# Two-layer graph kernel: reordered layer-0 engine schedule, column split in pieces, and DMA staging of layer-1 projection inputs

A Trainium2 kernel in raw Bass, reviewed for correctness before it was run.

## The reference

~~~python
import numpy as np
import jax
import jax.numpy as jnp
def _softmax(x, axis=-1):
    return jax.nn.softmax(x, axis=axis)
def _gelu(x):
    return jax.nn.gelu(x, approximate=True)
def _silu(x):
    return jax.nn.silu(x)
def _sigmoid(x):
    return jax.nn.sigmoid(x)
def _layernorm(x, axis=-1, eps=1e-5):
    m = jnp.mean(x, axis=axis, keepdims=True)
    v = jnp.var(x, axis=axis, keepdims=True)
    return (x - m) / jnp.sqrt(v + eps)
def _scatter_add(tgt, idx, src, axis=0):
    return tgt.at[idx].add(src)
def _segment_sum(src, seg, n):
    return jax.ops.segment_sum(src, seg, n)
kernel_name = 'mk_adj_preln_d2_adj_128_79e8d4'
def setup_inputs(seed: int = 0):
    np.random.seed(seed)
    _w = jnp.asarray
    def _rec_inputs():
        import jax
        import jax.numpy as jnp
        _gk = jax.random.key(seed)
        x = -0.0005207 + 1.001 * jax.random.normal(jax.random.fold_in(_gk, 1), (8192, 128), jnp.float32)
        _w = (1.0 + jnp.arange(8192, dtype=jnp.float32)) ** -0.5
        _w = _w / _w.mean()
        _pij = jnp.clip(0.00390625 * _w[:, None] * _w[None, :], 0.0, 1.0)
        _a = jax.random.uniform(jax.random.fold_in(_gk, 2), (8192, 8192)) < _pij
        _a = jnp.logical_or(_a, jnp.eye(8192, dtype=bool))
        _af = _a.astype(jnp.float32)
        _af = _af * jax.random.uniform(jax.random.fold_in(_gk, 3), (8192, 8192), jnp.float32, 0.05, 1)
        adj = _af
        return x, adj
    x, adj = _rec_inputs()
    def _L0_gnn_setup():
        import jax, jax.numpy as jnp
        import numpy as np
        N = 16384
        IN_DIM = 128
        OUT_DIM = 128
        def _message(X, A, W):
            deg = jnp.sum(A, axis=1, keepdims=True)
            A_norm = A / jnp.where(deg > 0, deg, 1.0)
            return A_norm @ X @ W
        key = jax.random.key(seed)
        k1, k2, k3, k4 = jax.random.split(key, 4)
        X = jax.random.normal(k1, (N, IN_DIM), dtype=jnp.float32)
        A = jax.random.uniform(k2, (N, N), dtype=jnp.float32)
        W_in = jax.random.normal(k3, (IN_DIM, OUT_DIM), dtype=jnp.float32) / np.sqrt(IN_DIM)
        W_out = jax.random.normal(k4, (IN_DIM, OUT_DIM), dtype=jnp.float32) / np.sqrt(IN_DIM)
        return {'X': X, 'A': A, 'W_in': W_in, 'W_out': W_out}
    _L0_gnn_all = _L0_gnn_setup()
    _L0_gnn_in = {k: v for k, v in _L0_gnn_all.items() if k in ('W_in', 'W_out', )}
    del _L0_gnn_all
    def _L1_gnn_setup():
        import jax, jax.numpy as jnp
        import numpy as np
        NEG = -9000000000000000.0
        ALPHA = 0.2
        key = jax.random.key(seed)
        k1, k2, k3, k4, k5 = jax.random.split(key, 5)
        N, F_in, F_out = (8192, 128, 128)
        x = jax.random.normal(k1, (N, F_in), dtype=jnp.float32)
        adj = jax.random.randint(k2, (N, N), 0, 2).astype(jnp.float32)
        W = jax.random.normal(k3, (F_in, F_out), dtype=jnp.float32) * (1.0 / np.sqrt(F_in))
        a1 = jax.random.normal(k4, (F_out,), dtype=jnp.float32) * (1.0 / np.sqrt(2 * F_out))
        a2 = jax.random.normal(k5, (F_out,), dtype=jnp.float32) * (1.0 / np.sqrt(2 * F_out))
        a_bias = jnp.zeros((1,), dtype=jnp.float32)
        return {'x': x, 'adj': adj, 'W': W, 'a1': a1, 'a2': a2, 'a_bias': a_bias}
    _L1_gnn_all = _L1_gnn_setup()
    _L1_gnn_in = {k: v for k, v in _L1_gnn_all.items() if k in ('W', 'a1', 'a2', 'a_bias', )}
    del _L1_gnn_all
    return {
        "x": x,
        "adj": adj,
        "L0_gnn_W_in": _L0_gnn_in["W_in"],
        "L0_gnn_W_out": _L0_gnn_in["W_out"],
        "L1_gnn_W": _L1_gnn_in["W"],
        "L1_gnn_a1": _L1_gnn_in["a1"],
        "L1_gnn_a2": _L1_gnn_in["a2"],
        "L1_gnn_a_bias": _L1_gnn_in["a_bias"],
    }
def reference(x, adj, L0_gnn_W_in, L0_gnn_W_out, L1_gnn_W, L1_gnn_a1, L1_gnn_a2, L1_gnn_a_bias):
    import jax
    import jax.numpy as jnp
    def _L0_gnn_ref(X, A, W_in, W_out):
        import jax, jax.numpy as jnp
        import numpy as np
        N = 16384
        IN_DIM = 128
        OUT_DIM = 128
        def _message(X, A, W):
            deg = jnp.sum(A, axis=1, keepdims=True)
            A_norm = A / jnp.where(deg > 0, deg, 1.0)
            return A_norm @ X @ W
        X_in = _message(X, A, W_in)
        X_out = _message(X, A.T, W_out)
        return X_in + X_out
    def _L1_gnn_ref(x, adj, W, a1, a2, a_bias):
        import jax, jax.numpy as jnp
        import numpy as np
        NEG = -9000000000000000.0
        ALPHA = 0.2
        h = x @ W
        s1 = h @ a1
        s2 = h @ a2
        e = jax.nn.leaky_relu(s1[:, None] + s2[None, :] + a_bias[0], negative_slope=ALPHA)
        e = jnp.where(adj > 0, e, NEG)
        attention = jax.nn.softmax(e, axis=1)
        return attention @ h
    h = jnp.maximum(_layernorm(x, axis=-1), 0.0)
    x = x + _L0_gnn_ref(h, adj, L0_gnn_W_in, L0_gnn_W_out)
    h = jnp.maximum(_layernorm(x, axis=-1), 0.0)
    x = x + _L1_gnn_ref(h, adj, L1_gnn_W, L1_gnn_a1, L1_gnn_a2, L1_gnn_a_bias)
    return x
_drawn_inputs = setup_inputs
def setup_inputs(seed=0):
    import zlib
    import numpy as np
    out = dict(_drawn_inputs(seed))
    spreads = {}
    factors = {}
    for name, (base, spread) in spreads.items():
        noise = np.random.default_rng([zlib.crc32(name.encode()), seed]).standard_normal(out[name].shape)
        drawn = base * np.exp(spread * noise) if base else spread * noise
        out[name] = jnp.asarray(drawn.astype(out[name].dtype))
    for name, factor in factors.items():
        out[name] = (out[name] * factor).astype(out[name].dtype)
    return out
~~~

## The kernel before

This version passed the check below.

Parts that the change does not touch are left out, as marked.

~~~python
from contextlib import ExitStack
import concourse.bass as bass
from concourse import mybir
F32 = mybir.dt.float32
F32R = mybir.dt.float32r
U8 = mybir.dt.uint8
ALU = mybir.AluOpType
ACT = mybir.ActivationFunctionType
AX_X = mybir.AxisListType.X
P = 128
EPS = 1e-5
SLOPE = 0.2
CAP = float(2.0 ** 90)
def graph_layers(nc, x, adj, w_in, w_out, w_att, a1, a2, a_bias, out):
    N, D = x.shape
    assert D == P
    NT = N // P
    IT = 4
    ROWS = IT * P
    IB = N // ROWS
    JT = 8
    COLS = JT * P
    CB = N // COLS
    STEPS = CB * IB
    SUB = JT // 2
    LNT = 8
# ... lines 27 to 29 left out
    mask_dram = nc.dram_tensor("mask_scratch", (IB, P, NT, ROWS), U8, kind="Internal").ap()
    out_rows = out.rearrange("(b t p) d -> b p t d", t=IT, p=P)
    with ExitStack() as whole:
        def keep(name, shape, dt=F32):
            return whole.enter_context(nc.sbuf_tensor(name, shape, dt))
# ... lines 35 to 44 left out
        newton = keep("newton", [P, 2, LNT])
        rstd = keep("rstd", [P, 2, LNT])
        shift = keep("shift", [P, 2, LNT])
        waits_done = whole.enter_context(nc.semaphore("waits_done"))
        def wait_alone(eng, sem, value):
            eng.wait_ge(sem, value)
            eng.sem_inc(waits_done, 1)
        STATS_CHAIN, FACTORS_CHAIN = 1, 5
# ... lines 53 to 75 left out
        with ExitStack() as ctx:
            def sb(name, shape, dt=F32):
                return ctx.enter_context(nc.sbuf_tensor(name, shape, dt))
            def sem(name):
                return ctx.enter_context(nc.semaphore(name))
            h0 = sb("h0", [P, N])
            a_tile = sb("a_tile", [P, 2, IT, COLS])
            lie_hi = sb("lie_hi", [P, 2, COLS], F32R)
            lie_lo = sb("lie_lo", [P, 2, COLS], F32R)
            turn_hi = sb("turn_hi", [P, 2, 2, ROWS], F32R)
            turn_lo = sb("turn_lo", [P, 2, 2, ROWS], F32R)
            mask = sb("mask", [P, 2, JT, ROWS], U8)
            rowh_hi = sb("rowh_hi", [P, 2, ROWS], F32R)
            rowh_lo = sb("rowh_lo", [P, 2, ROWS], F32R)
            colh_hi = sb("colh_hi", [P, COLS], F32R)
            colh_lo = sb("colh_lo", [P, COLS], F32R)
            turned = ctx.enter_context(nc.psum_tensor("turned", [P, 2, 2, ROWS], F32))
            acc_in = ctx.enter_context(nc.psum_tensor("acc_in", [P, 2, ROWS], F32))
            acc_out = ctx.enter_context(nc.psum_tensor("acc_out", [P, 2, COLS // 2], F32))
            TURN_SLOTS = LIE_SLOTS = ACC_SLOTS = 2
            LIE_CREDIT = 2 * SUB
            MASK_CREDIT = 16
            x_loaded = [sem(f"x_loaded{c}") for c in range(CB)]
            a_loaded = [sem(f"a_loaded{i}") for i in range(2)]
            mask_stored = [sem(f"mask_stored{i}") for i in range(2)]
            ident_zero = sem("ident_zero")
            ident_ready = sem("ident_ready")
            eps_ready = sem("eps_ready")
            sum_cleared = sem("sum_cleared")
            ln_chain = sem("ln_chain")
            stats_ready = sem("stats_ready")
            sqrt_done = sem("sqrt_done")
            factors_ready = sem("factors_ready")
            h0_ready = sem("h0_ready")
            rowh_hi_done = sem("rowh_hi_done")
            rowh_ready = sem("rowh_ready")
            colh_hi_done = sem("colh_hi_done")
            colh_ready = sem("colh_ready")
            turned_done = sem("turned_done")
            turn_hi_done = sem("turn_hi_done")
            turn_ready = sem("turn_ready")
            turn_used = sem("turn_used")
            mask_done = sem("mask_done")
            lie_hi_done = sem("lie_hi_done")
            lie_ready = sem("lie_ready")
            lie_used = sem("lie_used")
            in_added = sem("in_added")
            out_saved = sem("out_saved")
            block = ctx.enter_context(nc.Block("layer0"))
            @block.sync
            def _(sp):
                def load(b, c, par):
                    sp.dma_start(a_tile[:, par, :, :], adj_v[b, c]).then_inc(a_loaded[par], 16)
                def store_mask(n, b, c, par):
                    wait_alone(sp, mask_done, TURN_SLOTS + SUB * (n + 1))
                    sp.dma_start(mask_dram[b, :, bass.ds(c * JT, JT), :], mask[:, par, :, :]) \
                        .then_inc(mask_stored[par], 16)
                load(0, 0, 0)
                load(1, 0, 1)
                with sp.Fori(1, STEPS // 2) as g:
                    for par in range(2):
                        n = 2 * g + par
                        sp.wait_ge(turned_done, SUB * (n - 1))
                        wait_alone(sp, lie_ready, SUB * (n - 1))
                        load(n & (IB - 1), n // IB, par)
                        store_mask(n - 2, (n - 2) & (IB - 1), (n - 2) // IB, par)
                for par in range(2):
                    store_mask(STEPS - 2 + par, IB - 2 + par, CB - 1, par)
                for par in range(2):
                    sp.wait_ge(mask_stored[par], MASK_CREDIT + 16 * (STEPS // 2))
            @block.tensor
            def _(pe):
                def turn(n, u, par):
                    m = SUB * n + u
                    pe.wait_ge(turn_ready, m + 1)
                    for k in range(2):
                        for t in range(IT):
                            ins = pe.transpose(turned[:, u % 2, k, bass.ts(t, P)],
                                               a_tile[:, par, t, bass.ts(2 * u + k, P)], ident[:, :])
                    ins.then_inc(turned_done, 1)
                def lying_product(n, u, par, first):
                    pe.wait_ge(lie_ready, SUB * n + u + 1)
                    hi, lo = (h[:, par, bass.ts(u, P)] for h in (rowh_hi, rowh_lo))
                    s = u % 2
                    for i, (h, a) in enumerate(((hi, lie_hi), (hi, lie_lo), (lo, lie_hi))):
                        for half in range(2):
                            ins = pe.matmul(acc_out[:, half, :], h, a[:, s, bass.ts(half, COLS // 2)],
                                            start=(first and u == 0 and i == 0), stop=(i == 2),
                                            skip_group_check=True)
                    ins.then_inc(lie_used, 1)
                def turned_product(n, u, par):
                    pe.wait_ge(turn_ready, TURN_SLOTS + SUB * n + u + 1)
                    s = u % 2
                    for k in range(2):
                        hi, lo = (h[:, bass.ts(2 * u + k, P)] for h in (colh_hi, colh_lo))
                        for i, (h, a) in enumerate(((hi, turn_hi), (hi, turn_lo), (lo, turn_hi))):
                            ins = pe.matmul(acc_in[:, par, :], h, a[:, s, k, :],
                                            start=(u == 0 and k == 0 and i == 0),
                                            stop=(u == SUB - 1 and k == 1 and i == 2))
                    ins.then_inc(turn_used, 1)
                def pair(c, p, first):
                    for par in range(2):
                        n = IB * c + 2 * p + par
                        new = first and par == 0
                        pe.wait_ge(a_loaded[par], 16 * ((IB // 2) * c + p + 1))
                        turn(n, 0, par)
                        turn(n, 1, par)
                        for u in range(SUB):
                            if u == 0:
                                pe.wait_ge(rowh_ready, n + 1)
                                if new:
                                    pe.wait_ge(out_saved, c + 1)
                            lying_product(n, u, par, new)
                            if u == 0:
                                pe.wait_ge(in_added, n + 1)
                                if new:
                                    pe.wait_ge(colh_ready, c + 1)
                            turned_product(n, u, par)
                            if u + 2 < SUB:
                                turn(n, u + 2, par)
                pe.wait_ge(ident_ready, 1)
                with pe.Fori(0, CB) as c:
                    pair(c, 0, True)
                    with pe.Fori(1, IB // 2) as p:
                        pair(c, p, False)
            @block.scalar
            def _(act):
                for c in range(CB):
                    act.dma_start(out_sum[:, bass.ts(c, LNT * P)].rearrange("p (t d) -> p t d", d=P),
                                  x_rows[c]).then_inc(x_loaded[c], 16)
                def layer_norm(c):
                    act.wait_ge(stats_ready, c + 1)
                    nc.scalar.activation(std[:, 0, :], moments[:, 0, :, 1], ACT.Sqrt, bias=eps[:, 0:1]) \
                        .then_inc(sqrt_done, 1)
                    act.wait_ge(factors_ready, c + 1)
                    for t in range(LNT):
                        at = bass.ds((c * LNT + t) * P, P)
                        ins = nc.scalar.activation(h0[:, at], out_sum[:, at], ACT.Relu,
                                                   bias=shift[:, 0, t:t + 1], scale=rstd[:, 0, t:t + 1])
                    ins.then_inc(h0_ready, 1)
                def pair(c, p):
                    for par in range(2):
                        n = IB * c + 2 * p + par
                        b = 2 * p + par
                        act.wait_ge(a_loaded[par], 16 * ((IB // 2) * c + p + 1))
                        for u in range(SUB):
                            m = SUB * n + u
                            s = u % 2
                            act.wait_ge(lie_used, m + LIE_CREDIT - LIE_SLOTS + 1)
                            nc.scalar.activation(lie_hi[:, s, :], a_tile[:, par, u, :], ACT.Copy,
                                                 accum_out=row_parts[:, b * IT + u, bass.ds(c, 1)]) \
                                .then_inc(lie_hi_done, 1)
                            act.wait_ge(turned_done, m + 1)
                            act.wait_ge(turn_used, m + 1)
                            act.wait_ge(mask_done, m + 1)
                            for k in range(2):
                                ins = nc.scalar.activation(
                                    turn_hi[:, s, k, :], turned[:, s, k, :], ACT.Copy,
                                    accum_out=col_parts[:, c * JT + 2 * u + k, bass.ds(b, 1)])
                            ins.then_inc(turn_hi_done, 1)
                def save_out(c):
                    act.wait_ge(lie_used, LIE_CREDIT + SUB * IB * (c + 1))
                    nc.scalar.copy(out_sum[:, bass.ts(c, COLS)], acc_out[:, :, :].rearrange("p a b -> p (a b)")) \
                        .then_inc(out_saved, 1)
                act.wait_ge(eps_ready, 1)
                layer_norm(0)
                with act.Fori(0, CB - 1) as p:
                    pair(0, p)
                    layer_norm(p + 1)
                pair(0, CB - 1)
                save_out(0)
                with act.Fori(1, CB) as c:
                    with act.Fori(0, IB // 2) as p:
                        pair(c, p)
                    save_out(c)
            @block.vector
            def _(dve):
                dve.memset(eps[:, :], EPS).then_inc(eps_ready, 1)
                dve.sem_inc(turn_ready, TURN_SLOTS)
                dve.sem_inc(in_added, ACC_SLOTS)
                def layer_norm(c):
                    before = (STATS_CHAIN + FACTORS_CHAIN) * c
                    norm_stats(dve, LNT, 0, lambda t: out_sum[:, bass.ds((c * LNT + t) * P, P)],
                               ln_chain, before, stats_ready)
                    dve.wait_ge(sqrt_done, c + 1)
                    norm_factors(dve, LNT, 0, ln_chain, before + STATS_CHAIN, factors_ready)
                def add_in(n, b, par):
                    dve.wait_ge(turn_used, TURN_SLOTS + SUB * (n + 1))
                    rows = in_sum[:, bass.ts(b, ROWS)]
                    dve.tensor_tensor(rows, acc_in[:, par, :], rows, ALU.add).then_inc(in_added, 1)
                def pair(c, p, first=False):
                    for par in range(2):
                        n = IB * c + 2 * p + par
                        for u in range(SUB):
                            m = SUB * n + u
                            s = u % 2
                            dve.wait_ge(lie_hi_done, m + 1)
                            dve.tensor_tensor(lie_lo[:, s, :], a_tile[:, par, u, :],
                                              lie_hi[:, s, :].bitcast(F32), ALU.subtract).then_inc(lie_ready, 1)
                            dve.wait_ge(turn_hi_done, m + 1)
                            dve.tensor_tensor(turn_lo[:, s, :, :].rearrange("p a b -> p (a b)"),
                                              turned[:, s, :, :].rearrange("p a b -> p (a b)"),
                                              turn_hi[:, s, :, :].rearrange("p a b -> p (a b)").bitcast(F32),
                                              ALU.subtract).then_inc(turn_ready, 1)
                            if u == 0:
                                dve.wait_ge(mask_stored[par], MASK_CREDIT + 16 * ((IB // 2) * c + p))
                            dve.tensor_scalar(mask[:, par, 2 * u:2 * u + 2, :].rearrange("p a b -> p (a b)"),
                                              turn_hi[:, s, :, :].rearrange("p a b -> p (a b)").bitcast(F32),
                                              0.0, None, ALU.is_gt).then_inc(mask_done, 1)
                            if u == 1 and not (first and par == 0):
                                add_in(n - 1, (2 * p + par + IB - 1) & (IB - 1), 1 - par)
                dve.wait_ge(x_loaded[0], 16)
                layer_norm(0)
                dve.wait_ge(sum_cleared, 1)
                pair(0, 0, first=True)
                for c in range(1, CB):
                    dve.wait_ge(x_loaded[c], 16)
                layer_norm(1)
                with dve.Fori(1, CB - 1) as p:
                    pair(0, p)
                    wait_alone(dve, h0_ready, p + 1)
                    layer_norm(p + 1)
                pair(0, CB - 1)
                with dve.Fori(1, CB) as c:
                    with dve.Fori(0, IB // 2) as p:
                        pair(c, p)
                add_in(STEPS - 1, IB - 1, 1)
            @block.gpsimd
            def _(pool):
                pool.sem_inc(turn_used, TURN_SLOTS)
                pool.sem_inc(lie_used, LIE_CREDIT)
                pool.sem_inc(mask_done, TURN_SLOTS)
                pool.sem_inc(out_saved, 1)
                for par in range(2):
                    pool.sem_inc(mask_stored[par], MASK_CREDIT)
                nc.gpsimd.memset(ident[:, :], 0.0).then_inc(ident_zero, 1)
                pool.wait_ge(ident_zero, 1)
                nc.gpsimd.affine_select(out=ident[:, :], in_=ident[:, :], compare_op=ALU.not_equal, fill=1.0,
                                        base=0, pattern=[[-1, P]], channel_multiplier=1).then_inc(ident_ready, 1)
                nc.gpsimd.memset(in_sum[:, :], 0.0).then_inc(sum_cleared, 1)
                def split_rows(n, b, par):
                    pool.wait_ge(lie_used, LIE_CREDIT + SUB * (n - 1))
                    h = h0[:, bass.ts(b, ROWS)]
                    nc.gpsimd.tensor_copy(rowh_hi[:, par, :], h).then_inc(rowh_hi_done, 1)
                    wait_alone(pool, rowh_hi_done, n + 1)
                    nc.gpsimd.tensor_tensor(rowh_lo[:, par, :], h, rowh_hi[:, par, :].bitcast(F32),
                                            ALU.subtract).then_inc(rowh_ready, 1)
                def split_columns(c):
                    pool.wait_ge(turn_used, TURN_SLOTS + SUB * IB * c)
                    pool.wait_ge(h0_ready, c + 1)
                    h = h0[:, bass.ts(c, COLS)]
                    nc.gpsimd.tensor_copy(colh_hi[:, :], h).then_inc(colh_hi_done, 1)
                    wait_alone(pool, colh_hi_done, c + 1)
                    nc.gpsimd.tensor_tensor(colh_lo[:, :], h, colh_hi[:, :].bitcast(F32),
                                            ALU.subtract).then_inc(colh_ready, 1)
                pool.wait_ge(h0_ready, 1)
                split_rows(0, 0, 0)
                with pool.Fori(0, CB) as c:
                    split_columns(c)
                    with pool.Fori(0, IB // 2) as p:
                        for par in range(2):
                            n = IB * c + 2 * p + par
                            b = (2 * p + par + 1) & (IB - 1)
                            pool.wait_ge(h0_ready, b // 2 + 1)
                            split_rows(n + 1, b, 1 - par)
        with ExitStack() as ctx:
            def sb(name, shape, dt=F32):
                return ctx.enter_context(nc.sbuf_tensor(name, shape, dt))
            def sem(name):
                return ctx.enter_context(nc.semaphore(name))
            DE = D + 1
            SUBS = NT // 2
            CH = 8
            CHUNKS = NT // CH
            CSUB = CH // 2
            x1 = sb("x1", [P, NT, D])
            hv = sb("hv", [P, NT, DE])
            win = sb("win", [P, D])
# ... lines 354 to 366 left out
            inverse = sb("inverse", [P, 2, NT])
            z_in = sb("z_in", [P, 2, ROWS])
            z_out = sb("z_out", [P, 2, ROWS])
            hn = sb("hn", [P, 2, ROWS])
            hn_t = sb("hn_t", [P, 2, ROWS])
            h_sum = sb("h_sum", [P, IT, DE])
            h_mean = sb("h_mean", [P, D])
# ... lines 374 to 382 left out
            v_col = sb("v_col", [P, NT])
            c_row = sb("c_row", [P, 2, ROWS])
            m_tile = sb("m_tile", [P, 2, CH, ROWS], U8)
            r_tile = sb("r_tile", [P, 2, 2, ROWS])
            p_tile = sb("p_tile", [P, 4, 2, ROWS])
            empty = sb("empty", [P, IT])
            denom = sb("denom", [P, IT])
            invden = sb("invden", [P, IT])
            y = sb("y", [P, 2, IT, D])
            bank = [ctx.enter_context(nc.psum_tensor(f"bank{i}", [P, 512], F32)) for i in range(8)]
            x_loaded = [sem(f"x1_loaded{i}") for i in range(CB)]
            weights_loaded = sem("weights_loaded")
            consts = sem("consts")
            watt_turned = sem("watt_turned")
            watt_t_ready = sem("watt_t_ready")
            a1wide_ready = sem("a1wide_ready")
            wa_done = sem("wa_done")
            wa_ready = sem("wa_ready")
            deg_chain = sem("deg_chain")
            z_copied = sem("z_copied")
            projected = sem("projected")
            x1_part = sem("x1_part")
            x1_ready = sem("x1_ready")
            stats_chain = sem("stats_chain")
            factors_chain = sem("factors_chain")
            stats_ready = sem("stats1_ready")
            sqrt_done = sem("sqrt1_done")
            factors_ready = sem("factors1_ready")
            hn_ready = sem("hn_ready")
            hn_turned = sem("hn_turned")
            hn_t_ready = sem("hn_t_ready")
            h_done = sem("h_done")
# ... lines 415 to 428 left out
            p_ready = sem("p_ready")
            p_used = sem("p_used")
            acc_free = sem("acc_free")
            evac_chain = sem("evac_chain")
            y_ready = sem("y_ready")
            y_stored = [sem(f"y_stored{i}") for i in range(2)]
            y_free = sem("y_free")
            R_SLOTS, P_SLOTS = 2, 4
            block = ctx.enter_context(nc.Block("layer1"))
            @block.sync
            def _(sp):
                for c in range(CB):
                    sp.dma_start(x1[:, bass.ts(c, LNT), :], x_rows[c]).then_inc(x_loaded[c], 16)
                    if c == 0:
                        for dst, src in ((win[:, :], w_in), (wout[:, :], w_out), (watt[:, 0:D], w_att),
                                         (a1col[:, :], a1.rearrange("(d o) -> d o", o=1)),
                                         (a2col[:, :], a2.rearrange("(d o) -> d o", o=1)),
                                         (bias[:, :], a_bias.rearrange("(a o) -> a o", o=1).broadcast_to([P, 1]))):
                            sp.dma_start(dst, src).then_inc(weights_loaded, 16)
                def load_mask(b, chunk, s):
                    sp.dma_start(m_tile[:, s, :, :], mask_dram[b, :, bass.ds(chunk * CH, CH), :]) \
                        .then_inc(m_loaded[s], 16)
                load_mask(0, 0, 0)
                load_mask(0, 1, 1)
                with sp.Fori(1, IB * CHUNKS // 2) as g:
                    for s in range(2):
                        n = 2 * g + s
                        wait_alone(sp, p_ready, R_SLOTS + CSUB * (n - 1))
                        load_mask(n // CHUNKS, n & (CHUNKS - 1), s)
            @block.tensor
            def _(pe):
                pe.wait_ge(weights_loaded, 96)
                pe.transpose(bank[0][:, 0:D], watt[:, 0:D], ident[:, :]).then_inc(watt_turned, 1)
                pe.wait_ge(watt_t_ready, 1)
                pe.wait_ge(a1wide_ready, 1)
                pe.matmul(bank[1][:, 0:P], watt_t[:, :], a1wide[:, :], start=True, stop=True)
                pe.matmul(bank[2][:, 0:1], watt_t[:, :], a2col[:, :], start=True, stop=True).then_inc(wa_done, 1)
                pe.wait_ge(wa_ready, 2)
                def project(c, par):
                    pe.wait_ge(z_copied, c + 1)
                    pe.wait_ge(x1_ready, c + 1)
                    for t in range(IT):
                        pe.matmul(bank[par][:, bass.ts(t, D)], z_in[:, par, bass.ts(t, P)], win[:, :],
                                  start=True, stop=True)
                        ins = pe.matmul(bank[2 + par][:, bass.ts(t, D)], z_out[:, par, bass.ts(t, P)], wout[:, :],
                                        start=True, stop=True)
                    ins.then_inc(projected, 1)
                def turn_hn(c, par):
                    pe.wait_ge(hn_ready, 2 + c + 1)
                    for t in range(IT):
                        ins = pe.transpose(bank[4][:, bass.ts(t, P)], hn[:, par, bass.ts(t, P)], ident[:, :])
                    ins.then_inc(hn_turned, 1)
                def attend_inputs(c, par):
                    pe.wait_ge(hn_t_ready, c + 1)
                    pe.wait_ge(h_saved, c + 1)
                    pe.matmul(bank[5][:, 0:ROWS], wa1[:, :], hn_t[:, par, :], start=True, stop=True)
                    for t in range(IT):
                        ins = pe.matmul(bank[6 + t // 2][:, bass.ts(t % 2, DE)], hn_t[:, par, bass.ts(t, P)],
                                        watt[:, :], start=True, stop=True)
                    ins.then_inc(h_done, 1)
                project(0, 0)
                project(1, 1)
                with pe.Fori(1, IB // 2) as g:
                    for par in range(2):
                        turn_hn(2 * g + par - 2, par)
# ... lines 494 to 500 left out
                pe.wait_ge(top_chain, 2)
                pe.matmul(bank[1][:, 0:1], ones[0:1, :], top_one[:, :], start=True, stop=True).then_inc(top_spread, 1)
                pe.wait_ge(sum_done, IB + 1)
                for t in range(IT):
# ... lines 505 to 507 left out
                def chunk(b, ch, s, par, first):
                    for i in range(CSUB):
# ... lines 510 to 512 left out
                        for half in range(2):
                            for t in range(IT):
                                ins = pe.matmul(bank[IT * par + t][:, 0:DE], p_tile[:, k, half, bass.ts(t, P)],
                                                hv[:, 2 * j + half, :],
                                                start=(first and i == 0 and half == 0), stop=(i == CSUB - 1 and half == 1),
                                                skip_group_check=True)
                        ins.then_inc(p_used, 1)
                with pe.Fori(0, IB // 2) as g:
# ... lines 521 to 530 left out
            @block.scalar
            def _(act):
                act.wait_ge(watt_turned, 1)
                nc.scalar.copy(watt_t[:, :], bank[0][:, 0:D]).then_inc(watt_t_ready, 1)
                act.wait_ge(wa_done, 1)
                nc.scalar.copy(wa1[:, :], bank[1][:, 0:P]).then_inc(wa_ready, 1)
                nc.scalar.copy(watt[:, D:DE], bank[2][:, 0:1]).then_inc(wa_ready, 1)
                def root(c, par):
                    act.wait_ge(stats_ready, c + 1)
                    nc.scalar.activation(std[:, par, 0:IT], moments[:, par, 0:IT, 1], ACT.Sqrt, bias=eps[:, 0:1]) \
                        .then_inc(sqrt_done, 1)
                def normalise(c, par):
                    act.wait_ge(factors_ready, c + 1)
                    for t in range(IT):
                        ins = nc.scalar.activation(hn[:, par, bass.ts(t, P)], x1[:, c * IT + t, :], ACT.Relu,
                                                   bias=shift[:, par, t:t + 1], scale=rstd[:, par, t:t + 1])
                    ins.then_inc(hn_ready, 1)
                def copy_turned(c, par):
                    act.wait_ge(hn_turned, c + 1)
                    nc.scalar.copy(hn_t[:, par, :], bank[4][:, :]).then_inc(hn_t_ready, 1)
                def save(c):
                    act.wait_ge(h_done, c + 1)
                    nc.scalar.copy(in_sum[:, bass.ts(c, ROWS)], bank[5][:, :])
                    for half in range(2):
# ... lines 555 to 572 left out
                s2 = hv[:, :, D]
                act.wait_ge(top_chain, 6)
                nc.scalar.activation(w_col[:, :], s2, ACT.Exp, bias=w_bias[:, 0:1], scale=1 - SLOPE).then_inc(w_ready, 1)
                nc.scalar.activation(v_col[:, :], s2, ACT.Exp, bias=v_bias[:, 0:1], scale=SLOPE).then_inc(v_ready, 1)
# ... lines 577 to 579 left out
                def chunk(b, ch, s, par):
                    for i in range(CSUB):
                        j = ch * CSUB + i
                        act.wait_ge(p_ready, b * SUBS + j + 1)
                        for half in range(2):
                            ins = nc.scalar.activation(r_tile[:, i % 2, half, :], c_row[:, par, :], ACT.Relu,
                                                       bias=minus1[:, 0:1], scale=w_col[:, bass.ds(2 * j + half, 1)])
                        ins.then_inc(r_ready, 1)
                c_of(0, 0)
                act.wait_ge(w_ready, 1)
                with act.Fori(0, IB // 2) as g:
                    for par in range(2):
                        b = 2 * g + par
                        act.wait_ge(c_ready, b + 1)
                        chunk(b, 0, 0, par)
                        c_of((b + 1) & (IB - 1), 1 - par)
# ... lines 596 to 598 left out
            def _(dve):
# ... lines 600 to 618 left out
                dve.scalar_tensor_tensor(out=guarded[:, :, :].rearrange("p a b -> p (a b)"),
                                         in0=guarded[:, :, :].rearrange("p a b -> p (a b)"), scalar=1.0,
                                         in1=positive[:, :, :].rearrange("p a b -> p (a b)"),
                                         op0=ALU.add, op1=ALU.subtract).then_inc(deg_chain, 1)
                dve.wait_ge(deg_chain, 4)
                dve.reciprocal(inverse[:, :, :], guarded[:, :, :]).then_inc(deg_chain, 1)
                dve.wait_ge(deg_chain, 5)
                def residual(c, par):
                    dve.wait_ge(projected, c + 1)
                    for t in range(IT):
                        row = x1[:, c * IT + t, :]
# ... lines 630 to 646 left out
                for c in range(CB):
                    dve.wait_ge(x_loaded[c], 16)
                residual(0, 0)
                residual(1, 1)
# ... lines 651 to 684 left out
                EVAC = 3
                def finish(b, par):
# ... lines 687 to 698 left out
                    for t in range(IT):
                        ins = dve.scalar_tensor_tensor(out=y[:, par, t, :], in0=bank[IT * par + t][:, 0:D],
                                                       scalar=invden[:, t:t + 1], in1=x1[:, b * IT + t, :],
                                                       op0=ALU.mult, op1=ALU.add)
                    ins.then_inc(acc_free, 1)
# ... lines 704 to 708 left out
                def row_block(g, par, first):
# ... lines 710 to 714 left out
                    if not first:
                        finish(b - 1, 1 - par)
                    with dve.Fori(1, CHUNKS // 2) as cp:
                        for s in range(2):
                            dve.wait_ge(m_loaded[s], 16 * (b * CHUNKS // 2 + cp + 1))
                            chunk(b, 2 * cp + s, s)
                dve.wait_ge(mean_saved, 1)
                cap(0, 0)
                row_block(0, 0, True)
                row_block(0, 1, False)
                with dve.Fori(1, IB // 2) as g:
                    for par in range(2):
                        row_block(g, par, False)
                finish(IB - 1, 1)
            @block.gpsimd
            def _(pool):
                pool.sem_inc(p_used, P_SLOTS)
                nc.gpsimd.memset(h_sum[:, :, :], 0.0).then_inc(sum_done, 1)
                def copy_z(c, par):
                    nc.gpsimd.tensor_copy(z_in[:, par, :], in_sum[:, bass.ts(c, ROWS)])
                    nc.gpsimd.tensor_copy(z_out[:, par, :], out_sum[:, bass.ts(c, ROWS)]).then_inc(z_copied, 1)
                def add_h(c):
                    pool.wait_ge(h_saved, 1 + c + 1)
                    wait_alone(pool, sum_done, c + 1)
                    nc.gpsimd.tensor_tensor(h_sum[:, :, :], h_sum[:, :, :], hv[:, bass.ds(c * IT, IT), :],
                                            ALU.add).then_inc(sum_done, 1)
                copy_z(0, 0)
                copy_z(1, 1)
                with pool.Fori(1, IB // 2) as g:
                    for par in range(2):
                        c = 2 * g + par
                        pool.wait_ge(projected, c - 1)
                        copy_z(c, par)
                        add_h(c - 2)
                add_h(IB - 2)
                add_h(IB - 1)
                pool.wait_ge(sum_done, IB + 1)
                pool.wait_ge(v_ready, 1)
                for ch in range(CHUNKS):
                    at = slice(ch * CH, ch * CH + CH)
                    v = v_col[:, at].rearrange("p (t o) -> p t o", o=1)
                    nc.gpsimd.tensor_tensor(hv[:, at, 0:D], hv[:, at, 0:D], v.broadcast_to([P, CH, D]), ALU.mult)
                    nc.gpsimd.tensor_copy(hv[:, at, D:DE], v).then_inc(hv_ready, 1)
                def store(g, par):
                    b = 2 * g + par
                    pool.wait_ge(y_ready, b + 1)
                    pool.dma_start(out_rows[b], y[:, par, :, :]).then_inc(y_stored[par], 16)
                    pool.wait_ge(y_stored[par], 16 * (g + 1))
                    pool.sem_inc(y_free, 1)
                with pool.Fori(0, IB // 2) as g:
                    for par in range(2):
                        store(g, par)
_INS = ["x", "adj", "L0_gnn_W_in", "L0_gnn_W_out", "L1_gnn_W", "L1_gnn_a1", "L1_gnn_a2", "L1_gnn_a_bias"]
def kernel(**inputs):
# ... lines 769 to 771 left out
    from concourse.bass_utils import run_bass_kernel_spmd as _run
    nc = _bacc.Bacc("TRN2", target_bir_lowering=False, num_devices=1)
    arrays, args = {}, []
    for name in _INS:
        a = _np.ascontiguousarray(inputs[name])
        arrays[f"in_{name}_dram"] = a
        args.append(nc.dram_tensor(f"in_{name}_dram", a.shape, _mybir.dt.from_np(a.dtype), kind="ExternalInput").ap())
    out = nc.dram_tensor("out_0_dram", inputs["x"].shape, _mybir.dt.float32, kind="ExternalOutput").ap()
# ... lines 780 to 783 left out
~~~

## The change

The layer-0 step is rescheduled so that PE, ACT and DVE work on two lying slices before the first turned slice, which keeps PE busy while the transposed tiles are split. The column factor `colh` is produced in four pieces, so the first turned product of a column block can start after a quarter of the split. In layer 1 the staging copies into `z_in` and `z_out` move from GpSimd to DMAs on the SP queue. The small weights are loaded ahead of `x1`, and GpSimd keeps the running sum of `h`.

~~~diff
--- before.py
+++ after.py
@@ -94,8 +94,9 @@
             acc_out = ctx.enter_context(nc.psum_tensor("acc_out", [P, 2, COLS // 2], F32))
             TURN_SLOTS = LIE_SLOTS = ACC_SLOTS = 2
             LIE_CREDIT = 2 * SUB
             MASK_CREDIT = 16
+            ORDER = [(True, 0), (True, 1), (False, 0), (False, 1), (True, 2), (False, 2), (True, 3), (False, 3)]
             x_loaded = [sem(f"x_loaded{c}") for c in range(CB)]
             a_loaded = [sem(f"a_loaded{i}") for i in range(2)]
             mask_stored = [sem(f"mask_stored{i}") for i in range(2)]
             ident_zero = sem("ident_zero")
@@ -162,10 +163,11 @@
                             ins = pe.matmul(acc_out[:, half, :], h, a[:, s, bass.ts(half, COLS // 2)],
                                             start=(first and u == 0 and i == 0), stop=(i == 2),
                                             skip_group_check=True)
                     ins.then_inc(lie_used, 1)
-                def turned_product(n, u, par):
+                def turned_product(n, u, par, c):
                     pe.wait_ge(turn_ready, TURN_SLOTS + SUB * n + u + 1)
+                    pe.wait_ge(colh_ready, SUB * c + u + 1)
                     s = u % 2
                     for k in range(2):
                         hi, lo = (h[:, bass.ts(2 * u + k, P)] for h in (colh_hi, colh_lo))
                         for i, (h, a) in enumerate(((hi, turn_hi), (hi, turn_lo), (lo, turn_hi))):
@@ -178,22 +180,22 @@
                         n = IB * c + 2 * p + par
                         new = first and par == 0
                         pe.wait_ge(a_loaded[par], 16 * ((IB // 2) * c + p + 1))
                         turn(n, 0, par)
+                        pe.wait_ge(rowh_ready, n + 1)
+                        if new:
+                            pe.wait_ge(out_saved, c + 1)
+                        lying_product(n, 0, par, new)
                         turn(n, 1, par)
-                        for u in range(SUB):
-                            if u == 0:
-                                pe.wait_ge(rowh_ready, n + 1)
-                                if new:
-                                    pe.wait_ge(out_saved, c + 1)
-                            lying_product(n, u, par, new)
-                            if u == 0:
-                                pe.wait_ge(in_added, n + 1)
-                                if new:
-                                    pe.wait_ge(colh_ready, c + 1)
-                            turned_product(n, u, par)
-                            if u + 2 < SUB:
-                                turn(n, u + 2, par)
+                        lying_product(n, 1, par, False)
+                        pe.wait_ge(in_added, n + 1)
+                        turned_product(n, 0, par, c)
+                        turn(n, 2, par)
+                        turned_product(n, 1, par, c)
+                        turn(n, 3, par)
+                        for u in range(2, SUB):
+                            lying_product(n, u, par, False)
+                            turned_product(n, u, par, c)
                 pe.wait_ge(ident_ready, 1)
                 with pe.Fori(0, CB) as c:
                     pair(c, 0, True)
                     with pe.Fori(1, IB // 2) as p:
@@ -217,15 +219,17 @@
                     for par in range(2):
                         n = IB * c + 2 * p + par
                         b = 2 * p + par
                         act.wait_ge(a_loaded[par], 16 * ((IB // 2) * c + p + 1))
-                        for u in range(SUB):
+                        for lying, u in ORDER:
                             m = SUB * n + u
                             s = u % 2
-                            act.wait_ge(lie_used, m + LIE_CREDIT - LIE_SLOTS + 1)
-                            nc.scalar.activation(lie_hi[:, s, :], a_tile[:, par, u, :], ACT.Copy,
-                                                 accum_out=row_parts[:, b * IT + u, bass.ds(c, 1)]) \
-                                .then_inc(lie_hi_done, 1)
+                            if lying:
+                                act.wait_ge(lie_used, m + LIE_CREDIT - LIE_SLOTS + 1)
+                                nc.scalar.activation(lie_hi[:, s, :], a_tile[:, par, u, :], ACT.Copy,
+                                                     accum_out=row_parts[:, b * IT + u, bass.ds(c, 1)]) \
+                                    .then_inc(lie_hi_done, 1)
+                                continue
                             act.wait_ge(turned_done, m + 1)
                             act.wait_ge(turn_used, m + 1)
                             act.wait_ge(mask_done, m + 1)
                             for k in range(2):
@@ -265,14 +269,16 @@
                     dve.tensor_tensor(rows, acc_in[:, par, :], rows, ALU.add).then_inc(in_added, 1)
                 def pair(c, p, first=False):
                     for par in range(2):
                         n = IB * c + 2 * p + par
-                        for u in range(SUB):
+                        for lying, u in ORDER:
                             m = SUB * n + u
                             s = u % 2
-                            dve.wait_ge(lie_hi_done, m + 1)
-                            dve.tensor_tensor(lie_lo[:, s, :], a_tile[:, par, u, :],
-                                              lie_hi[:, s, :].bitcast(F32), ALU.subtract).then_inc(lie_ready, 1)
+                            if lying:
+                                dve.wait_ge(lie_hi_done, m + 1)
+                                dve.tensor_tensor(lie_lo[:, s, :], a_tile[:, par, u, :],
+                                                  lie_hi[:, s, :].bitcast(F32), ALU.subtract).then_inc(lie_ready, 1)
+                                continue
                             dve.wait_ge(turn_hi_done, m + 1)
                             dve.tensor_tensor(turn_lo[:, s, :, :].rearrange("p a b -> p (a b)"),
                                               turned[:, s, :, :].rearrange("p a b -> p (a b)"),
                                               turn_hi[:, s, :, :].rearrange("p a b -> p (a b)").bitcast(F32),
@@ -322,13 +328,15 @@
                                             ALU.subtract).then_inc(rowh_ready, 1)
                 def split_columns(c):
                     pool.wait_ge(turn_used, TURN_SLOTS + SUB * IB * c)
                     pool.wait_ge(h0_ready, c + 1)
-                    h = h0[:, bass.ts(c, COLS)]
-                    nc.gpsimd.tensor_copy(colh_hi[:, :], h).then_inc(colh_hi_done, 1)
-                    wait_alone(pool, colh_hi_done, c + 1)
-                    nc.gpsimd.tensor_tensor(colh_lo[:, :], h, colh_hi[:, :].bitcast(F32),
-                                            ALU.subtract).then_inc(colh_ready, 1)
+                    for u in range(SUB):
+                        at = bass.ts(u, COLS // SUB)
+                        h = h0[:, bass.ds(c * COLS + u * (COLS // SUB), COLS // SUB)]
+                        nc.gpsimd.tensor_copy(colh_hi[:, at], h).then_inc(colh_hi_done, 1)
+                        wait_alone(pool, colh_hi_done, SUB * c + u + 1)
+                        nc.gpsimd.tensor_tensor(colh_lo[:, at], h, colh_hi[:, at].bitcast(F32),
+                                                ALU.subtract).then_inc(colh_ready, 1)
                 pool.wait_ge(h0_ready, 1)
                 split_rows(0, 0, 0)
                 with pool.Fori(0, CB) as c:
                     split_columns(c)
@@ -398,9 +406,9 @@
             a1wide_ready = sem("a1wide_ready")
             wa_done = sem("wa_done")
             wa_ready = sem("wa_ready")
             deg_chain = sem("deg_chain")
-            z_copied = sem("z_copied")
+            z_loaded = [sem(f"z_loaded{i}") for i in range(2)]
             projected = sem("projected")
             x1_part = sem("x1_part")
             x1_ready = sem("x1_ready")
             stats_chain = sem("stats_chain")
@@ -437,15 +445,24 @@
             block = ctx.enter_context(nc.Block("layer1"))
             @block.sync
             def _(sp):
                 for c in range(CB):
-                    sp.dma_start(x1[:, bass.ts(c, LNT), :], x_rows[c]).then_inc(x_loaded[c], 16)
                     if c == 0:
                         for dst, src in ((win[:, :], w_in), (wout[:, :], w_out), (watt[:, 0:D], w_att),
                                          (a1col[:, :], a1.rearrange("(d o) -> d o", o=1)),
                                          (a2col[:, :], a2.rearrange("(d o) -> d o", o=1)),
                                          (bias[:, :], a_bias.rearrange("(a o) -> a o", o=1).broadcast_to([P, 1]))):
                             sp.dma_start(dst, src).then_inc(weights_loaded, 16)
+                    sp.dma_start(x1[:, bass.ts(c, LNT), :], x_rows[c]).then_inc(x_loaded[c], 16)
+                def load_z(c, par):
+                    sp.dma_start(z_in[:, par, :], in_sum[:, bass.ts(c, ROWS)]).then_inc(z_loaded[par], 16)
+                    sp.dma_start(z_out[:, par, :], out_sum[:, bass.ts(c, ROWS)]).then_inc(z_loaded[par], 16)
+                load_z(0, 0)
+                load_z(1, 1)
+                with sp.Fori(1, IB // 2) as g:
+                    for par in range(2):
+                        wait_alone(sp, projected, 2 * g + par - 1)
+                        load_z(2 * g + par, par)
                 def load_mask(b, chunk, s):
                     sp.dma_start(m_tile[:, s, :, :], mask_dram[b, :, bass.ds(chunk * CH, CH), :]) \
                         .then_inc(m_loaded[s], 16)
                 load_mask(0, 0, 0)
@@ -464,9 +481,9 @@
                 pe.matmul(bank[1][:, 0:P], watt_t[:, :], a1wide[:, :], start=True, stop=True)
                 pe.matmul(bank[2][:, 0:1], watt_t[:, :], a2col[:, :], start=True, stop=True).then_inc(wa_done, 1)
                 pe.wait_ge(wa_ready, 2)
                 def project(c, par):
-                    pe.wait_ge(z_copied, c + 1)
+                    pe.wait_ge(z_loaded[par], 32 * (c // 2 + 1))
                     pe.wait_ge(x1_ready, c + 1)
                     for t in range(IT):
                         pe.matmul(bank[par][:, bass.ts(t, D)], z_in[:, par, bass.ts(t, P)], win[:, :],
                                   start=True, stop=True)
@@ -729,26 +746,15 @@
             @block.gpsimd
             def _(pool):
                 pool.sem_inc(p_used, P_SLOTS)
                 nc.gpsimd.memset(h_sum[:, :, :], 0.0).then_inc(sum_done, 1)
-                def copy_z(c, par):
-                    nc.gpsimd.tensor_copy(z_in[:, par, :], in_sum[:, bass.ts(c, ROWS)])
-                    nc.gpsimd.tensor_copy(z_out[:, par, :], out_sum[:, bass.ts(c, ROWS)]).then_inc(z_copied, 1)
                 def add_h(c):
                     pool.wait_ge(h_saved, 1 + c + 1)
                     wait_alone(pool, sum_done, c + 1)
                     nc.gpsimd.tensor_tensor(h_sum[:, :, :], h_sum[:, :, :], hv[:, bass.ds(c * IT, IT), :],
                                             ALU.add).then_inc(sum_done, 1)
-                copy_z(0, 0)
-                copy_z(1, 1)
-                with pool.Fori(1, IB // 2) as g:
-                    for par in range(2):
-                        c = 2 * g + par
-                        pool.wait_ge(projected, c - 1)
-                        copy_z(c, par)
-                        add_h(c - 2)
-                add_h(IB - 2)
-                add_h(IB - 1)
+                with pool.Fori(0, IB) as c:
+                    add_h(c)
                 pool.wait_ge(sum_done, IB + 1)
                 pool.wait_ge(v_ready, 1)
                 for ch in range(CHUNKS):
                     at = slice(ch * CH, ch * CH + CH)
~~~

## The check

The check is the build for the chip, then a run in the instruction-level simulator with its race detector on. The run must end, and the outputs must be finite and agree with the reference within bounds. The ways it can end:

A. it passes
B. a data race: two accesses to the same memory (SBUF, PSUM or DRAM) that nothing orders, a PSUM bank conflict among them
C. a semaphore race: a wait that different increments can meet, or an increment or clear that is not ordered with a wait and can change what the wait sees
D. deadlock or hang: instructions wait on each other for ever, whether the build finds the cycle, the simulator stops, or the run times out
E. NaN or inf turns up in an output or on the way
F. wrong values: finite, but they differ from the reference by more than the check allows
G. a read of memory that was never written or still holds another tile's data, or an access out of bounds
H. the build refuses the kernel: no space, an operand or instruction that the hardware rules do not allow, or a check of the builder such as low-precision accumulation
I. the chip stops the program with an error

## The review, before the run

The constants are IB=16, CB=8, SUB=4, STEPS=128, and m=4n+u.

**Layer-0 order, hang.** Per step PE now runs t0 l0 t1 l1 p0 t2 p1 t3 l2 p2 l3 p3, where t is a transpose, l a lying product and p a turned product. ACT and DVE both follow `ORDER`: L0 L1 T0 T1 L2 T2 L3 T3.
- L(m) waits `lie_used >= m+7`. With the credit of 8 this means l(m-2) is done. L0 and L1 need l2 and l3 of the previous step; L2 and L3 need l0 and l1, which PE issues before p0.
- T2 needs t2, p0 and mask 0. PE issues p0 and then t2, and of this step's turned slices both need only DVE's T0. T3 needs t3, p1 and mask 1, which of this step's turned slices need only T1.
- l2 follows t3 on PE and needs L2, which ACT and DVE issue straight after T1. l3 needs L3, which follows T2. T2 never needs l2 or l3, so no cycle forms.
- DVE's `add_in(n-1)` at T1 needs p3 of step n-1, which is earlier on PE. p0 waits `in_added >= n+1`, which is `add_in(n-2)`, issued during step n-1.
- `save_out(c)` needs l3 of the block's last step; its L3 precedes it on ACT.

**Layer-0 buffers.**
- `lie_hi` and `lie_lo`: the slot is released by `lie_used` of m-2, and that product itself waited on `lie_ready`.
- `turn_hi` and `turn_lo`: `turn_used` and `mask_done` of m-2 still guard them.
- `turned`: PE rewrites a slot only after `turn_ready >= m+1`, so `turn_lo` of m-2 has read it. The other slot is in other banks.
- `a_tile`: SP still waits for 4(n-1) on `turned_done` and on `lie_ready`, which covers all of step n-2.
- `mask`: the `mask_stored` wait stays at u==0, ahead of all four mask writes of the step.
- Accumulation: `start` falls only on l0 of a new block, since the other calls pass `False`, and on p0 with k=0, i=0. The banks number 4+2+2=8 and no two groups share one.

**Column pieces.** Piece u writes columns 256u to 256u+255. `turned_product` reads `bass.ts(2*u+k, P)`, the same range. Both `colh_hi_done` and `colh_ready` reach 4c+u+1 after piece u, matching both waits. Overwriting still waits `turn_used >= 2+64c`. The extra `colh_ready` waits in later steps of a block are already met.

**Layer-1 staging.** Each load adds 32 to `z_loaded[par]`. PE waits `32*(c//2+1)`, giving 32, 64, up to 256 per parity.
- Two DMAs share the semaphore, but only the full total is awaited. The next pair on that parity starts after `projected >= c-1`, meaning project(c-2) is done, and that project had already waited for the previous total. No wait can be met by a mixture of increments.
- The same wait frees `z_in` and `z_out`.
- `save(c)` overwrites `in_sum` block c only after `h_done`, downstream of project(c), so the DMA read has finished.
- Layer-0 writes to `in_sum` and `out_sum` are ordered by the block end. The previous GpSimd copies and the `x1` loads into reused space relied on the same boundary.
- Mask loads now queue behind the z loop on SP, but nothing before the attention phase needs them. The z loop ends on `projected >= 14`, which does not depend on masks.

**GpSimd sum.** `Fori(0, IB)` runs `add_h` for c=0..15. `sum_done` goes from 1 to 17, equal to the later `IB + 1` wait. `h_saved` does not depend on GpSimd.

**Shapes and numerics.** The z copies are fp32 to fp32, 128×512, with no cast, so SP may issue them. Product order within each accumulator is unchanged, and so are the `accum_out` columns.

**Least trusted place.** `sp.dma_start(z_in[:, par, :], in_sum[:, bass.ts(c, ROWS)])` has a register-held SBUF source offset. The DMAs shown before use register offsets only on the DRAM side. The Trainium skill's page "DMA: Bandwidth & Descriptors" puts the SBUF base at entry 0 of the DGE table, so such addressing has a route. The partition is dim 0 and the last dim is contiguous. `c // 2` on a register expression already occurs on other engines.

Chances: A 87%, B 3%, C 2%, D 2%, E 0.5%, F 1.5%, G 0.5%, H 3%, I 0.5%.

Forecast: A

## The result

The version passed the check.

## Which parts matter

Each of these was run through the same check:

- the change without its part at lines 269 to 330 (from `for u in range(SUB):`) of the kernel before: deadlocked ("DeadlockException: Deadlock detected! / simulate(): machine quiescent with 52 timeline(s) still parked — deadlock: /   core 0 I-1476: parked on SemWait { wait: SyncWait { sync_type: semaphore, id: 127, ant_name: Some("turn_hi_done"), wait_mode: sem_ge_imm, wait_value: Some(4), wait_reg: None }, receive_overhead_ns: 7 }")

## Why

**What the run with a part left out shows.** Within lines 269 to 330 of the kernel before, the change touches two things: DVE's order in `pair`, and `split_columns` on GpSimd. Without that part, DVE goes back to L0 T0 L1 T1 (L = lying, T = turned). `split_columns` goes back to one increment of `colh_ready` per column block. PE keeps `pe.wait_ge(colh_ready, SUB * c + u + 1)`.

The code order in step n=0 is:
- PE issues `turned_product(n, 0, par, c)`, `turn(n, 2, par)`, `turned_product(n, 1, par, c)`, then `turn(n, 3, par)`.
- ACT's T3 waits `turned_done >= 4`, and DVE's T3 waits `turn_hi_done >= 4`.
- GpSimd runs `split_columns(0)`, then its row splits. `split_columns(1)` follows that whole loop.

PE's second turned product needs `colh_ready >= 2`, and the count is 1. `turn(n, 3, par)` behind it is never issued, so ACT's T3 waits and DVE waits on ACT. GpSimd cannot supply the missing increment. At n=1 its `pool.wait_ge(h0_ready, b // 2 + 1)` needs 2, and ACT's `layer_norm(1)` stands after the `pair` in which ACT is stuck. The printed waiter, `turn_hi_done` with immediate value 4, fits DVE at m=3 of its unrolled `pair(0, 0, first=True)`.

In the full change each piece adds one, so after piece u of block c the count is 4c+u+1, exactly what PE asks. Piece u writes 256 columns, and the product reads `bass.ts(2 * u + k, P)`, the same 256. Pieces combined with the old `c + 1` wait would leave the products on pieces 1 to 3 of block 0 unordered with the writes of their columns. From block 1 on, the increments of earlier blocks would already meet that wait, so piece 0 would be unguarded too (not run).

**Engine order.** ACT and DVE share `ORDER`. `lying_product(n, 1, par, False)` stands before the first turned product on PE and needs L1. T2 needs `turn(n, 2, par)`, which follows that turned product. L1 must therefore come before T2, and `ORDER` has it so. Putting `(False, 2)` ahead of `(True, 1)` would close a cycle (not run). DVE's old order has L1 before T2 as well, so by the code it would not hang by itself (not run).

**Slots.** `act.wait_ge(lie_used, m + LIE_CREDIT - LIE_SLOTS + 1)` is m+7, meaning the product of m-2 is done. For `turn_hi`, the waits on `turn_used` and `mask_done` at m+1 do the same against a credit of 2. These counts follow m, which each kind still visits in rising order, so the regrouping leaves them valid.

**z staging.** Each `load_z` adds 32 to `z_loaded[par]`, and PE waits `32 * (c // 2 + 1)`. The next load on that parity follows `wait_alone(sp, projected, 2 * g + par - 1)`, so the earlier total has been waited for and the tiles have been read. A per-DMA threshold of 16 could be met by a mixture of the two DMAs (not run).

**Sum.** `add_h` runs for c = 0 to 15 and takes `sum_done` from 1 to 17, which is `IB + 1`.

**Not settled.** The run without the part removes the DVE order and the column pieces together; only the counting above tells them apart. No run isolates the PE and ACT order, the z DMAs or the GpSimd loop. Whether the change is faster is not shown.

## On a chip

The pass shows the ordering and the values in the simulator; no chip run is shown, so timing and the chip's own float32r rounding in the hi/lo split stay open. The Trainium skill's page "DMA: Bandwidth & Descriptors" says that two DMAs in flight on one semaphore can let an intermediate threshold pass early. By the code, `z_loaded` is awaited only at its full total, so that hazard should not arise.

## The review in hindsight

The forecast of A was right. The step that decided it was the count under "Column pieces": "Both `colh_hi_done` and `colh_ready` reach 4c+u+1 after piece u, matching both waits." The run without the DVE and GpSimd part bears it out: with one increment per block, PE's second turned product has no source for `colh_ready >= 2`, and the machine stops with DVE at `turn_hi_done` 4.

The order argument, T2 and T3 needing their transposes and earlier masks and products but not l2 or l3 of the same step, is sound and consistent with the pass.

The place named as least trusted, the SP DMA with a register-held SBUF source offset, gave no trouble in the build or the simulator. Giving H 3% was reasonable caution. No real flaw shows.

## What to carry to other kernels

When one producer step is cut into pieces, change the increments and every wait on that semaphore together, and count both over a whole trip: here a wait of `SUB * c + u + 1` against one increment per block deadlocked in the run with the part left out. The instruction named in a deadlock message may stand several engines away from the missing increment, so follow each wait back to the count that can never be reached. When two DMAs in flight together share a semaphore, wait only for the full total, and check that the next pair is issued after that total has been waited for and, where it rewrites the same tiles, after their last read.
